# Layer 1 edge pipeline: separate loads and semaphores for radial features and edge vectors, and matmuls issued one group earlier

A Trainium2 kernel in raw Bass, reviewed for correctness before it was run.

## The reference

~~~python
import numpy as np
import jax
import jax.numpy as jnp
def _softmax(x, axis=-1):
    return jax.nn.softmax(x, axis=axis)
def _gelu(x):
    return jax.nn.gelu(x, approximate=True)
def _silu(x):
    return jax.nn.silu(x)
def _sigmoid(x):
    return jax.nn.sigmoid(x)
def _layernorm(x, axis=-1, eps=1e-05):
    m = jnp.mean(x, axis=axis, keepdims=True)
    v = jnp.var(x, axis=axis, keepdims=True)
    return (x - m) / jnp.sqrt(v + eps)
def _scatter_add(tgt, idx, src, axis=0):
    return tgt.at[idx].add(src)
def _segment_sum(src, seg, n):
    return jax.ops.segment_sum(src, seg, n)
kernel_name = 'mk_gnn_preln_d2_gnn_r16_b1b9ad'
def setup_inputs(seed: int=0):
    np.random.seed(seed)
    _w = jnp.asarray
    def _rec_inputs():
        import jax
        import jax.numpy as jnp
        _gk = jax.random.key(seed)
        x = -0.0005121 + 1.001 * jax.random.normal(jax.random.fold_in(_gk, 1), (6250, 160), jnp.float32)
        src = jax.random.randint(jax.random.fold_in(_gk, 2), (200000,), 0, 6250, jnp.int32)
        dst = jnp.minimum((6250 * jax.random.uniform(jax.random.fold_in(_gk, 3), (200000,)) ** 2.0).astype(jnp.int32), 99999)
        _o = jnp.argsort(dst, stable=True)
        src = src[_o]
        dst = dst[_o]
        edge_attr_16 = jax.random.uniform(jax.random.fold_in(_gk, 12), (200000, 16), jnp.float32, 0.0, 1)
        edge_attr_4 = 0.000898722 + 1.00012 * jax.random.normal(jax.random.fold_in(_gk, 13), (200000, 4), jnp.float32)
        node_vec1 = jax.random.uniform(jax.random.fold_in(_gk, 15), (6250, 1), jnp.float32, 0.0, 1)
        return (x, src, dst, edge_attr_16, edge_attr_4, node_vec1)
    x, src, dst, edge_attr_16, edge_attr_4, node_vec1 = _rec_inputs()
    def _L0_gnn_setup():
        import jax, jax.numpy as jnp
        import numpy as np
        N, E = (1250, 20000)
        CS, CV = (64, 32)
        AS_, AV, H = (16, 8, 4)
        NB = 16
        SQRT3 = 1.7320508075688772
        SQRT2 = 1.4142135623730951
        EPS = 1e-05
        def _cg_tp(s, v, y0, y1, w_ss, w_sv, w_vs, w_vv0, w_vv1):
            out_s = jnp.concatenate([w_ss * s * y0[:, None], w_vv0 * (jnp.einsum('eci,ei->ec', v, y1) / SQRT3)], axis=-1)
            out_v = jnp.concatenate([(w_sv * s)[:, :, None] * y1[:, None, :], (w_vs * jnp.ones_like(v[..., 0]))[..., None] * v * y0[:, None, None], (w_vv1 * jnp.ones_like(v[..., 0]))[..., None] * (jnp.cross(v, y1[:, None, :]) / SQRT2)], axis=1)
            return (out_s, out_v)
        def _equiv_layernorm(s, v, gamma_s, beta_s, gamma_v):
            mu = jnp.mean(s, axis=-1, keepdims=True)
            var = jnp.var(s, axis=-1, keepdims=True)
            s_n = (s - mu) * jax.lax.rsqrt(var + EPS) * gamma_s + beta_s
            rms = jnp.sqrt(jnp.mean(jnp.sum(v * v, axis=-1), axis=-1, keepdims=True) + EPS)
            v_n = v / rms[..., None] * gamma_v[None, :, None]
            return (s_n, v_n)
        key = jax.random.key(seed)
        ks = jax.random.split(key, 26)
        def rn(k, shape, fan):
            return jax.random.normal(k, shape, jnp.float32) / np.sqrt(fan)
        D1S, D1V = (CS + CV, CS + 2 * CV)
        WN = 2 * CS + 3 * CV
        inp = {'node': jax.random.normal(ks[0], (N, CS + 3 * CV), jnp.float32), 'edge_index': jax.random.randint(ks[1], (2, E), 0, N, jnp.int64 if jax.config.jax_enable_x64 else jnp.int32), 'rbf': jax.random.uniform(ks[2], (E, NB), jnp.float32), 'rsh': jax.random.normal(ks[3], (E, 4), jnp.float32), 'gamma_s': jnp.ones((CS,), jnp.float32), 'beta_s': jnp.zeros((CS,), jnp.float32), 'gamma_v': jnp.ones((CV,), jnp.float32), 'Ws_src': rn(ks[4], (CS, CS), CS), 'Wv_src': rn(ks[5], (CV, CV), CV), 'Ws_dst': rn(ks[6], (CS, CS), CS), 'Wv_dst': rn(ks[7], (CV, CV), CV), 'W_rbf': rn(ks[8], (NB, WN), NB), 'W_alpha': rn(ks[9], (D1S, H * AS_), D1S), 'alpha_dot': rn(ks[10], (1, H, AS_), AS_), 'Ws_val': rn(ks[11], (D1S, CS), D1S), 'Wv_val': rn(ks[12], (D1V, CV), D1V), 'Wg': rn(ks[13], (CS, CV), CS), 'w2_ss': rn(ks[14], (CS,), 1), 'w2_sv': rn(ks[15], (CS,), 1), 'w2_vs': rn(ks[16], (CV,), 1), 'w2_vv0': rn(ks[17], (CV,), 1), 'w2_vv1': rn(ks[18], (CV,), 1), 'Ws_vlin': rn(ks[19], (D1S, H * AS_), D1S), 'Wv_vlin': rn(ks[20], (D1V, H * AV), D1V), 'Wps': rn(ks[21], (H * AS_, CS), H * AS_), 'Wpv': rn(ks[22], (H * AV, CV), H * AV)}
        return inp
    _L0_gnn_all = _L0_gnn_setup()
    _L0_gnn_in = {k: v for k, v in _L0_gnn_all.items() if k in ('gamma_s', 'beta_s', 'gamma_v', 'Ws_src', 'Wv_src', 'Ws_dst', 'Wv_dst', 'W_rbf', 'W_alpha', 'alpha_dot', 'Ws_val', 'Wv_val', 'Wg', 'w2_ss', 'w2_sv', 'w2_vs', 'w2_vv0', 'w2_vv1', 'Ws_vlin', 'Wv_vlin', 'Wps', 'Wpv')}
    del _L0_gnn_all
    def _L1_gnn_setup():
        import jax, jax.numpy as jnp
        import numpy as np
        N = 1250
        E = 20000
        MUL0 = 64
        MUL1 = 32
        FC_IN = 16
        FC_H = 64
        WNUM = 192
        key = jax.random.key(seed)
        ks = jax.random.split(key, 16)
        return {'x': jax.random.normal(ks[0], (N, MUL0 + 3 * MUL1), jnp.float32), 'node_attr': jnp.ones((N, 1), jnp.float32), 'edge_scalars': jax.random.normal(ks[1], (E, FC_IN), jnp.float32), 'edge_attr_sh': jax.random.normal(ks[2], (E, 4), jnp.float32), 'edge_src': jax.random.randint(ks[3], (E,), 0, N), 'edge_dst': jax.random.randint(ks[4], (E,), 0, N), 'Wfc1': jax.random.normal(ks[5], (FC_IN, FC_H), jnp.float32), 'Wfc2': jax.random.normal(ks[6], (FC_H, WNUM), jnp.float32), 'Wsc0': jax.random.normal(ks[7], (MUL0, MUL0), jnp.float32), 'Wsc1': jax.random.normal(ks[8], (MUL1, MUL1), jnp.float32), 'Wl1_0': jax.random.normal(ks[9], (MUL0, MUL0), jnp.float32), 'Wl1_1': jax.random.normal(ks[10], (MUL1, MUL1), jnp.float32), 'Wl2_s': jax.random.normal(ks[11], (MUL0 + MUL1, MUL0), jnp.float32), 'Wl2_v': jax.random.normal(ks[12], (MUL0 + MUL1, MUL1), jnp.float32), 'Wa': 0.1 * jax.random.normal(ks[13], (MUL0 + MUL1, 1), jnp.float32)}
    _L1_gnn_all = _L1_gnn_setup()
    _L1_gnn_in = {k: v for k, v in _L1_gnn_all.items() if k in ('Wfc1', 'Wfc2', 'Wsc0', 'Wsc1', 'Wl1_0', 'Wl1_1', 'Wl2_s', 'Wl2_v', 'Wa')}
    del _L1_gnn_all
    return {'x': x, 'src': src, 'dst': dst, 'edge_attr_16': edge_attr_16, 'edge_attr_4': edge_attr_4, 'node_vec1': node_vec1, 'L0_gnn_gamma_s': _L0_gnn_in['gamma_s'], 'L0_gnn_beta_s': _L0_gnn_in['beta_s'], 'L0_gnn_gamma_v': _L0_gnn_in['gamma_v'], 'L0_gnn_Ws_src': _L0_gnn_in['Ws_src'], 'L0_gnn_Wv_src': _L0_gnn_in['Wv_src'], 'L0_gnn_Ws_dst': _L0_gnn_in['Ws_dst'], 'L0_gnn_Wv_dst': _L0_gnn_in['Wv_dst'], 'L0_gnn_W_rbf': _L0_gnn_in['W_rbf'], 'L0_gnn_W_alpha': _L0_gnn_in['W_alpha'], 'L0_gnn_alpha_dot': _L0_gnn_in['alpha_dot'], 'L0_gnn_Ws_val': _L0_gnn_in['Ws_val'], 'L0_gnn_Wv_val': _L0_gnn_in['Wv_val'], 'L0_gnn_Wg': _L0_gnn_in['Wg'], 'L0_gnn_w2_ss': _L0_gnn_in['w2_ss'], 'L0_gnn_w2_sv': _L0_gnn_in['w2_sv'], 'L0_gnn_w2_vs': _L0_gnn_in['w2_vs'], 'L0_gnn_w2_vv0': _L0_gnn_in['w2_vv0'], 'L0_gnn_w2_vv1': _L0_gnn_in['w2_vv1'], 'L0_gnn_Ws_vlin': _L0_gnn_in['Ws_vlin'], 'L0_gnn_Wv_vlin': _L0_gnn_in['Wv_vlin'], 'L0_gnn_Wps': _L0_gnn_in['Wps'], 'L0_gnn_Wpv': _L0_gnn_in['Wpv'], 'L1_gnn_Wfc1': _L1_gnn_in['Wfc1'], 'L1_gnn_Wfc2': _L1_gnn_in['Wfc2'], 'L1_gnn_Wsc0': _L1_gnn_in['Wsc0'], 'L1_gnn_Wsc1': _L1_gnn_in['Wsc1'], 'L1_gnn_Wl1_0': _L1_gnn_in['Wl1_0'], 'L1_gnn_Wl1_1': _L1_gnn_in['Wl1_1'], 'L1_gnn_Wl2_s': _L1_gnn_in['Wl2_s'], 'L1_gnn_Wl2_v': _L1_gnn_in['Wl2_v'], 'L1_gnn_Wa': _L1_gnn_in['Wa']}
def reference(x, src, dst, edge_attr_16, edge_attr_4, node_vec1, L0_gnn_gamma_s, L0_gnn_beta_s, L0_gnn_gamma_v, L0_gnn_Ws_src, L0_gnn_Wv_src, L0_gnn_Ws_dst, L0_gnn_Wv_dst, L0_gnn_W_rbf, L0_gnn_W_alpha, L0_gnn_alpha_dot, L0_gnn_Ws_val, L0_gnn_Wv_val, L0_gnn_Wg, L0_gnn_w2_ss, L0_gnn_w2_sv, L0_gnn_w2_vs, L0_gnn_w2_vv0, L0_gnn_w2_vv1, L0_gnn_Ws_vlin, L0_gnn_Wv_vlin, L0_gnn_Wps, L0_gnn_Wpv, L1_gnn_Wfc1, L1_gnn_Wfc2, L1_gnn_Wsc0, L1_gnn_Wsc1, L1_gnn_Wl1_0, L1_gnn_Wl1_1, L1_gnn_Wl2_s, L1_gnn_Wl2_v, L1_gnn_Wa):
    import jax
    import jax.numpy as jnp
    def _L0_gnn_ref(node, rbf, rsh, gamma_s, beta_s, gamma_v, Ws_src, Wv_src, Ws_dst, Wv_dst, W_rbf, W_alpha, alpha_dot, Ws_val, Wv_val, Wg, w2_ss, w2_sv, w2_vs, w2_vv0, w2_vv1, Ws_vlin, Wv_vlin, Wps, Wpv, edge_index):
        import jax, jax.numpy as jnp
        import numpy as np
        N, E = (1250, 20000)
        CS, CV = (64, 32)
        AS_, AV, H = (16, 8, 4)
        NB = 16
        SQRT3 = 1.7320508075688772
        SQRT2 = 1.4142135623730951
        EPS = 1e-05
        def _cg_tp(s, v, y0, y1, w_ss, w_sv, w_vs, w_vv0, w_vv1):
            out_s = jnp.concatenate([w_ss * s * y0[:, None], w_vv0 * (jnp.einsum('eci,ei->ec', v, y1) / SQRT3)], axis=-1)
            out_v = jnp.concatenate([(w_sv * s)[:, :, None] * y1[:, None, :], (w_vs * jnp.ones_like(v[..., 0]))[..., None] * v * y0[:, None, None], (w_vv1 * jnp.ones_like(v[..., 0]))[..., None] * (jnp.cross(v, y1[:, None, :]) / SQRT2)], axis=1)
            return (out_s, out_v)
        def _equiv_layernorm(s, v, gamma_s, beta_s, gamma_v):
            mu = jnp.mean(s, axis=-1, keepdims=True)
            var = jnp.var(s, axis=-1, keepdims=True)
            s_n = (s - mu) * jax.lax.rsqrt(var + EPS) * gamma_s + beta_s
            rms = jnp.sqrt(jnp.mean(jnp.sum(v * v, axis=-1), axis=-1, keepdims=True) + EPS)
            v_n = v / rms[..., None] * gamma_v[None, :, None]
            return (s_n, v_n)
        n = node.shape[0]
        e = rsh.shape[0]
        s = node[:, :CS]
        v = node[:, CS:].reshape(n, CV, 3)
        s_n, v_n = _equiv_layernorm(s, v, gamma_s, beta_s, gamma_v)
        src, dst = (edge_index[0], edge_index[1])
        msg_s = (s_n @ Ws_src)[src] + (s_n @ Ws_dst)[dst]
        msg_v = jnp.einsum('ncx,cd->ndx', v_n, Wv_src)[src] + jnp.einsum('ncx,cd->ndx', v_n, Wv_dst)[dst]
        y0, y1 = (rsh[:, 0], rsh[:, 1:4])
        w1 = rbf @ W_rbf
        m1_s, m1_v = _cg_tp(msg_s, msg_v, y0, y1, w1[:, :CS], w1[:, CS:2 * CS], w1[:, 2 * CS:2 * CS + CV], w1[:, 2 * CS + CV:2 * CS + 2 * CV], w1[:, 2 * CS + 2 * CV:])
        a = (m1_s @ W_alpha).reshape(e, H, AS_)
        a = jnp.where(a > 0, a, 0.2 * a)
        a = jnp.sum(a * alpha_dot, axis=-1, keepdims=True)
        amax = jax.ops.segment_max(a, dst, num_segments=n)
        amax = jnp.where(jnp.isfinite(amax), amax, 0.0)
        ex = jnp.exp(a - amax[dst])
        den = jax.ops.segment_sum(ex, dst, num_segments=n)
        alpha = ex / (den[dst] + 1e-16)
        val_s = m1_s @ Ws_val
        val_v = jnp.einsum('ecx,cd->edx', m1_v, Wv_val)
        val_v = val_v * jax.nn.sigmoid(val_s @ Wg)[..., None]
        val_s = jax.nn.sigmoid(val_s)
        m2_s, m2_v = _cg_tp(val_s, val_v, y0, y1, w2_ss, w2_sv, w2_vs, w2_vv0, w2_vv1)
        hs = (m2_s @ Ws_vlin).reshape(e, H, AS_)
        hv = jnp.einsum('ecx,cd->edx', m2_v, Wv_vlin).reshape(e, H, AV, 3)
        h = jnp.concatenate([hs, hv.reshape(e, H, AV * 3)], axis=-1)
        agg = jax.ops.segment_sum(alpha * h, dst, num_segments=n)
        agg_s = agg[:, :, :AS_].reshape(n, H * AS_)
        agg_v = agg[:, :, AS_:].reshape(n, H * AV, 3)
        out = node + jnp.concatenate([agg_s @ Wps, jnp.einsum('ncx,cd->ndx', agg_v, Wpv).reshape(n, CV * 3)], axis=-1)
        return out
    def _L1_gnn_ref(x, node_attr, edge_scalars, edge_attr_sh, edge_src, edge_dst, Wfc1, Wfc2, Wsc0, Wsc1, Wl1_0, Wl1_1, Wl2_s, Wl2_v, Wa):
        import jax, jax.numpy as jnp
        import numpy as np
        N = 1250
        E = 20000
        MUL0 = 64
        MUL1 = 32
        FC_IN = 16
        FC_H = 64
        WNUM = 192
        n = x.shape[0]
        x0 = x[:, :MUL0]
        x1 = x[:, MUL0:].reshape(n, MUL1, 3)
        a = node_attr
        h = jax.nn.silu(edge_scalars @ (Wfc1 / jnp.sqrt(jnp.float32(FC_IN))))
        w = h @ (Wfc2 / jnp.sqrt(jnp.float32(FC_H)))
        w0 = w[:, :64]
        w1 = w[:, 64:128]
        w2 = w[:, 128:160]
        w3 = w[:, 160:192]
        inv8 = 1.0 / jnp.sqrt(jnp.float32(MUL0))
        inv32 = 1.0 / jnp.sqrt(jnp.float32(MUL1))
        sc = jnp.concatenate([x0 @ Wsc0 * a * inv8, (jnp.einsum('num,uv->nvm', x1, Wsc1) * a[..., None] * inv32).reshape(n, 3 * MUL1)], axis=1)
        f0 = x0 @ Wl1_0 * a * inv8
        f1 = jnp.einsum('num,uv->nvm', x1, Wl1_1) * a[..., None] * inv32
        e0 = f0[edge_src]
        e1 = f1[edge_src]
        sh0 = edge_attr_sh[:, :1]
        sh1 = edge_attr_sh[:, 1:4]
        mid0 = w0 * e0 * sh0
        mid1 = w3 * jnp.einsum('eum,em->eu', e1, sh1) / jnp.sqrt(3.0)
        mid2 = w1[:, :, None] * e0[:, :, None] * sh1[:, None, :]
        mid3 = w2[:, :, None] * e1 * sh0[:, :, None]
        cnt = jnp.clip(jax.ops.segment_sum(jnp.ones(edge_dst.shape, x.dtype), edge_dst, num_segments=n), 1.0)
        def smean(v):
            s = jax.ops.segment_sum(v, edge_dst, num_segments=n)
            return s / cnt.reshape((n,) + (1,) * (v.ndim - 1))
        n0, n1 = (smean(mid0), smean(mid1))
        n2, n3 = (smean(mid2), smean(mid3))
        scal = jnp.concatenate([n0, n1], axis=1)
        vec = jnp.concatenate([n2, n3], axis=1)
        inv96 = 1.0 / jnp.sqrt(jnp.float32(MUL0 + MUL1))
        alpha = scal @ Wa * a * inv96
        out_s = scal @ Wl2_s * a * inv96
        out_v = jnp.einsum('num,uv->nvm', vec, Wl2_v) * a[..., None] * inv96
        conv = jnp.concatenate([out_s, out_v.reshape(n, 3 * MUL1)], axis=1)
        return sc + alpha * conv
    edge_index = jnp.stack([src, dst])
    h = jnp.maximum(_layernorm(x, axis=-1), 0.0)
    x = x + _L0_gnn_ref(h, edge_attr_16, edge_attr_4, L0_gnn_gamma_s, L0_gnn_beta_s, L0_gnn_gamma_v, L0_gnn_Ws_src, L0_gnn_Wv_src, L0_gnn_Ws_dst, L0_gnn_Wv_dst, L0_gnn_W_rbf, L0_gnn_W_alpha, L0_gnn_alpha_dot, L0_gnn_Ws_val, L0_gnn_Wv_val, L0_gnn_Wg, L0_gnn_w2_ss, L0_gnn_w2_sv, L0_gnn_w2_vs, L0_gnn_w2_vv0, L0_gnn_w2_vv1, L0_gnn_Ws_vlin, L0_gnn_Wv_vlin, L0_gnn_Wps, L0_gnn_Wpv, edge_index)
    h = jnp.maximum(_layernorm(x, axis=-1), 0.0)
    x = x + _L1_gnn_ref(h, node_vec1, edge_attr_16, edge_attr_4, src, dst, L1_gnn_Wfc1, L1_gnn_Wfc2, L1_gnn_Wsc0, L1_gnn_Wsc1, L1_gnn_Wl1_0, L1_gnn_Wl1_1, L1_gnn_Wl2_s, L1_gnn_Wl2_v, L1_gnn_Wa)
    return x
_drawn_inputs = setup_inputs
def setup_inputs(seed=0):
    import zlib
    import numpy as np
    out = dict(_drawn_inputs(seed))
    spreads = {'L0_gnn_gamma_s': (1.0, 0.6), 'L0_gnn_beta_s': (0.0, 0.8), 'L0_gnn_gamma_v': (1.0, 0.6)}
    factors = {'L0_gnn_w2_vv1': 2.802,
     'L1_gnn_Wfc1': 8.0,
     'L1_gnn_Wfc2': 8.0,
     'L1_gnn_Wl1_0': 8.0,
     'L1_gnn_Wl1_1': 8.0,
     'L1_gnn_Wl2_s': 8.0,
     'L1_gnn_Wl2_v': 8.0,
     'L1_gnn_Wa': 8.0,
     'L1_gnn_Wsc0': 64.0,
     'L1_gnn_Wsc1': 64.0}
    for name, (base, spread) in spreads.items():
        noise = np.random.default_rng([zlib.crc32(name.encode()), seed]).standard_normal(out[name].shape)
        drawn = base * np.exp(spread * noise) if base else spread * noise
        out[name] = jnp.asarray(drawn.astype(out[name].dtype))
    for name, factor in factors.items():
        out[name] = (out[name] * factor).astype(out[name].dtype)
    return out
~~~

## The kernel before

This version passed the check below.

Parts that the change does not touch are left out, as marked.

~~~python
import math
from contextlib import ExitStack
import numpy as np
import concourse.bass as bass
from concourse import mybir
F32 = mybir.dt.float32
I32 = mybir.dt.int32
ALU = mybir.AluOpType
ACT = mybir.ActivationFunctionType
AX = mybir.AxisListType
P = 128
N_NODES, N_EDGES = 6250, 200000
CS, CV, NB, HEADS, AS, AV = 64, 32, 16, 4, 16, 8
D = CS + 3 * CV
TILES = 4
GE = TILES * P
NG = -(-N_EDGES // GE)
NG_PAD = 392
GROUP_ROWS = 98
NT = -(-N_NODES // P)
CH = 7
NCH = NT // CH
NODES_PAD = NT * P
STATE_ROWS = 50 * P
HW = 1 + AS + 3 * AV
SW = HEADS * (1 + HW)
QW = CS + 1 + 3 * CV + 1
LEAST = -1e30
EPS = 1e-5
R2, R3 = 1 / math.sqrt(2.0), 1 / math.sqrt(3.0)
MAX_W = 50 * NG_PAD
PAIRS = NG_PAD // 2
SUM = CS + 3 * CV + 3 * CS + 3 * CV
# ... lines 34 to 53 left out
def program(nc, ctx, A, out):
    def sb(name, shape, dt=F32):
        return ctx.enter_context(nc.sbuf_tensor(name, shape, dt))
    def sem(name):
        return ctx.enter_context(nc.semaphore(name))
    def dram(name, shape, dt=F32):
        return nc.dram_tensor(name, shape, dt, kind="Internal").ap()
# ... lines 61 to 83 left out
    def sb0(name, shape, dt=F32):
        return lx.enter_context(nc.sbuf_tensor(name, shape, dt))
# ... lines 86 to 94 left out
    psum = [ctx.enter_context(nc.psum_tensor(f"bank_pair_{i}", [P, 1024], F32)) for i in range(4)]
    def heads(ap):
        return ap.rearrange("p (h c) -> p h c", h=HEADS)
    with ExitStack() as sx:
        def tmp(name, shape, dt=F32):
            return sx.enter_context(nc.sbuf_tensor(name, shape, dt))
# ... lines 101 to 119 left out
        with nc.Block() as block:
            @block.sync
            def _(sp):
# ... lines 123 to 203 left out
                sp.dma_start(row[:], group_dram.rearrange("k g -> (k g)").unsqueeze(0).rearrange("o (k g) -> o k g", k=2)).then_inc(s_row, 16)
                sp.dma_start(least_bc[:], group_dram[0, :].partition_broadcast(P)).then_inc(s_meta, 16)
                sp.wait_ge(s_init, 1)
                for i in range(5):
# ... lines 208 to 212 left out
            def _(pool):
# ... lines 214 to 217 left out
                pool.affine_select(out=ident[:], in_=ident[:], compare_op=ALU.not_equal, fill=1.0, base=0,
                                   pattern=[[-1, P]], channel_multiplier=1).then_inc(s_ident, 1)
                pool.tensor_copy(iota_row[:], iota_i[:]).then_inc(s_ident, 1)
                pool.tensor_copy(iota_col[:], iota_ci[:]).then_inc(s_ident, 1)
            @block.tensor
            def _(pe):
                pe.wait_ge(s_load, n_load[0])
                nc.tensor.matmul(psum[0][0:64, 0:32], val_t[:, 0:64], wg[:], start=True, stop=True)
                nc.tensor.matmul(psum[0][0:96, 512:544], val_t[:, 64:160], wg[:], start=True, stop=True).then_inc(s_gate, 1)
            @block.vector
            def _(dve):
# ... lines 229 to 297 left out
    def project_act(act, it, both, S):
        act.wait_ge(S["tr"], it + 1)
        nc.scalar.activation(S["nts"][:], psum[0][0:64, 0:CH * P], ACT.Copy)
        nc.scalar.activation(S["ntv"][:], psum[1][0:96, 0:CH * P], ACT.Copy).then_inc(S["trc"], 1)
        for t in range(CH):
            bank = psum[2 + t % 2]
# ... lines 304 to 310 left out
    with ExitStack() as sx:
        def tmp(name, shape, dt=F32):
            return sx.enter_context(nc.sbuf_tensor(name, shape, dt))
# ... lines 314 to 320 left out
        S = {n: sem("n0_" + n) for n in ("x", "var", "std", "node", "tr", "trc", "pj", "pjc", "ch", "tick", "out")}
# ... lines 322 to 425 left out
def mid_use(slot, use):
    return use if slot == 1 else use - 1
def group_of(ap, g):
    return ap[g] if isinstance(g, int) else ap[bass.ds(g, 1)].squeeze(0)
def layer0(nc, ctx, A, K):
# ... lines 431 to 434 left out
    s = {n: ctx.enter_context(nc.semaphore("l0_" + n)) for n in (
# ... lines 436 to 442 left out
    with ExitStack() as sx:
        def tmp(name, shape, dt=F32):
            return sx.enter_context(nc.sbuf_tensor(name, shape, dt))
# ... lines 446 to 469 left out
        M = {"at_node": at_node, "to_node": to_node, "iota_row": iota_row, "dst_more": tmp("dst_more", [P, GE], I32),
# ... lines 471 to 491 left out
        with nc.Block() as block:
            @block.sync
            def _(sp):
                def load_edge(g, slot):
                    for k in range(4):
                        rows = slice(NB * k, NB * k + NB)
                        sp.dma_start(rbf4[slot][rows, :], group_of(A["rbf"], g)).then_inc(s[f"edge{slot}"], 16)
                        sp.dma_start(y16[slot][rows, :], group_of(A["y"], g)[k, :].partition_broadcast(NB)).then_inc(s[f"edge{slot}"], 16)
                def load_dst(g, slot):
                    sp.dma_start(dst_bc[slot][:], group_of(A["dst_rows"], g).partition_broadcast(P)).then_inc(s[f"dst{slot}"], 16)
                def load_more_dst(g, w):
                    wait_apart(sp, s["more_at"], w, s["tick_s"])
                    sp.dma_start(M["dst_more"][:], group_of(A["dst_rows"], g).partition_broadcast(P)).then_inc(s["more_dst"], 16)
                def step(g, slot, use, now, mid, late):
                    if now:
# ... lines 507 to 509 left out
                        else:
                            wait_apart(sp, s["scaled"], g, s["tick_s"])
                        load_edge(g + 1, 1 - slot)
                        if mid:
                            wait_apart(sp, s["at_node"], g, s["tick_s"])
                        load_dst(g + 1, 1 - slot)
                        if late:
                            wait_apart(sp, s["value_block"], g * 5 - 5, s["tick_s"])
                        y = group_of(A["y"], g)
                        sp.dma_start(y_all[slot][:], y.partition_broadcast(P)).then_inc(s[f"wide{slot}"], 16)
# ... lines 520 to 525 left out
                total = sp.value_load(window_from[0:1, NG:NG + 1], min_val=1, max_val=MAX_W)
                wait_apart(sp, s["state_out"], total * 16 + 16, s["tick_s"])
                sp.wait_ge(s[f"dst{NG % 2}"], 16 * (NG // 2 + 1))
            @block.gpsimd
            def _(pool):
                def wait(sm, value):
                    wait_apart(pool, sm, value, s["tick"])
                def gather(g, slot, use, fresh):
                    if not fresh:
                        wait(s[f"got{slot}"], use * 128)
                    pool.tensor_copy(idx[slot][:], idx_all[:, bass.ds(g, 1), :].rearrange("p a c -> p (a c)")).then_inc(s["indexed"], 1)
                    wait(s["indexed"], g + 1)
                    if not fresh:
                        wait(s["summed"], g - 1)
# ... lines 540 to 673 left out
            def _(act):
# ... lines 675 to 683 left out
                def step(g, slot, use, now, mid, late):
# ... lines 685 to 707 left out
                    if now:
                        act.wait_ge(s["message"], g + 1)
                        nc.scalar.activation(th[:], messages[:, :, 96:192], ACT.Tanh, scale=0.5).then_inc(s["tanh"], 1)
                        nc.scalar.activation(rl[:], messages[:, :, 192:256], ACT.Relu, scale=0.8).then_inc(s["relu"], 1)
                        act.wait_ge(s["tanh"], g + 1)
                        nc.scalar.activation(gated[slot][:, :, 96:128], th[:, :, 0:32], ACT.Copy, bias=1.0)
                        nc.scalar.activation(gated[slot][:, :, 128:256].rearrange("p t (k c) -> p t k c", k=4),
# ... lines 715 to 720 left out
            def _(dve):
# ... lines 722 to 753 left out
                def step(g, slot, use, now, mid, late):
# ... lines 755 to 793 left out
                    if now:
                        dve.wait_ge(s["tanh"], g + 1)
                        dve.tensor_scalar(gates[:], th[:, :, 64:96], 1.0, None, ALU.add).then_inc(s["gate"], 1)
                        dve.wait_ge(s["gate"], g + 1)
# ... lines 798 to 813 left out
                schedule(step)(dve)
def window_rows(nc, sp, g, mid, late, window_from, least_i, table, st_in, st_out, s, load_more_dst=None):
    def row_of(q, steps):
        at = slice(q, q + 1) if isinstance(q, int) else bass.ds(q, 1)
        least = sp.value_load(least_i[0:1, at], min_val=0, max_val=N_NODES)
        return nc.s_assert_within(least + steps * P, 0, STATE_ROWS - P)
    def load(w, row):
        wait_apart(sp, s["state_out"], w * 16 + 16, s["tick_s"])
        sp.dma_start(st_in[:], table[bass.ds(row, P), :]).then_inc(s["state_in"], 16)
    def store(w, row):
        wait_apart(sp, s["merged"], w + 2, s["tick_s"])
        sp.dma_start(table[bass.ds(row, P), :], st_out[:]).then_inc(s["state_out"], 16)
    if late:
# ... lines 827 to 840 left out
def relate(pool, wait, g, K, s, M):
    at = slice(g, g + 1) if isinstance(g, int) else bass.ds(g, 1)
    least = K["least_bc"][:, at]
    pool.tensor_tensor(M["rel"][:], M["dst_f"][:], least.broadcast_to([P, TILES]), ALU.subtract)
    pool.tensor_tensor(M["first_node"][:], K["iota_col"][:], least, ALU.add).then_inc(s["related"], 1)
def masks(pool, M, slot, dst_bc, done_at, done):
    if dst_bc is not None:
# ... lines 848 to 851 left out
def first_masks(pool, wait, g, K, s, M, slot, late, dst_bc):
    at = slice(g, g + 1) if isinstance(g, int) else bass.ds(g, 1)
    if late:
        wait(s["window_sum"], first_window(pool, K["window_from"], g - 1) + 1)
    pool.tensor_copy(M["dst_f"][:], K["idx_all"][:, at, TILES:2 * TILES].rearrange("p a c -> p (a c)")).then_inc(s["dst_taken"], 1)
    wait(s["dst_taken"], g + 1)
    relate(pool, wait, g, K, s, M)
# ... lines 859 to 861 left out
def more_masks(pool, wait, g, K, s, M, slot, dst_rows):
# ... lines 863 to 865 left out
    def more(w):
        wait(s["window_sum"], w + 1)
        if dst_rows is not None:
            wait(s["more_dst"], w * 16 + 16)
        pool.tensor_copy(M["dst_f"][:], K["idx_all"][:, at, TILES:2 * TILES].rearrange("p a c -> p (a c)")).then_inc(s["more_step"], 1)
        wait(s["more_step"], w * 4 + 2)
        least = K["least_bc"][:, at]
        pool.tensor_tensor(M["rel"][:], M["dst_f"][:], least.broadcast_to([P, TILES]), ALU.subtract)
        pool.tensor_tensor(M["first_node"][:], K["iota_col"][:], least, ALU.add).then_inc(s["more_step"], 1)
        wait(s["more_step"], w * 4 + 3)
        pool.tensor_tensor(M["rel"][:], M["rel"][:], M["down"][:].broadcast_to([P, TILES]), ALU.subtract)
# ... lines 877 to 890 left out
def node1(nc, ctx, A, K):
    keep, ident, psum, state, attr = (K[n] for n in ("keep", "ident", "psum", "state", "attr"))
    chunk_rows, normalize, project_pe, project_act = (K[n] for n in ("chunk_rows", "normalize", "project_pe", "project_act"))
    with ExitStack() as sx:
        def tmp(name, shape, dt=F32):
            return sx.enter_context(nc.sbuf_tensor(name, shape, dt))
# ... lines 897 to 909 left out
        S = {n: ctx.enter_context(nc.semaphore("n1_" + n)) for n in (
# ... lines 911 to 913 left out
        with nc.Block() as block:
            @block.sync
            def _(sp):
                with sp.Fori(0, NCH) as it:
                    sp.dma_start(st[:], chunk_rows(state[0:NODES_PAD, :], it)).then_inc(S["x"], 16)
                    sp.wait_ge(S["f"], it + 1)
                    sp.dma_start(chunk_rows(K["f_tab"], it), f_out[:]).then_inc(S["out"], 16)
                    wait_apart(sp, S["out"], it * 16 + 16, S["tick"])
            @block.vector
# ... lines 923 to 956 left out
            def _(act):
                with act.Fori(0, NCH) as it:
                    act.wait_ge(S["at"], it + 1)
                    nc.scalar.activation(agg_ta[:], psum[0][:, 0:CH * P], ACT.Copy)
                    nc.scalar.activation(agg_tb[:], psum[1][0:CV, 0:CH * P], ACT.Copy).then_inc(S["atc"], 1)
                    for t in range(CH):
                        act.wait_ge(S["res"], it * CH + t + 1)
                        nc.scalar.activation(res[:, t, :], psum[2 + t % 2][:, 0:D], ACT.Copy).then_inc(S["resc"], 1)
                    act.wait_ge(S["var"], it + 1)
                    nc.scalar.activation(stats[:, 1, :], stats[:, 1, :], ACT.Sqrt).then_inc(S["std"], 1)
                    project_act(act, it, both, S)
            @block.tensor
            def _(pe):
                with pe.Fori(0, NCH) as it:
                    pe.wait_ge(S["agg"], it + 1)
                    for t in range(CH):
                        c = slice(t * P, (t + 1) * P)
                        nc.tensor.transpose(psum[0][:, c], agg[:, t, 0:P], ident[:])
                        last = nc.tensor.transpose(psum[1][0:CV, c], agg[:, t, P:D], ident[:])
                    last.then_inc(S["at"], 1)
                    pe.wait_ge(S["atc"], it + 1)
                    for t in range(CH):
                        c = slice(t * P, (t + 1) * P)
                        if t >= 2:
                            pe.wait_ge(S["resc"], it * CH + t - 1)
                        nc.tensor.matmul(psum[2 + t % 2][:, 0:D], agg_ta[:, c], K["w_out_a"][:], start=True, stop=False)
                        nc.tensor.matmul(psum[2 + t % 2][:, 0:D], agg_tb[:, c], K["w_out_b"][:], start=False,
                                         stop=True).then_inc(S["res"], 1)
                    project_pe(pe, it, node, K["w_n1s"], K["w_n1v"], S)
def by_fours(step):
    def run(eng):
        for g in range(4):
            step(0, g)
        with eng.Fori(1, NG_PAD // 4 - 1) as i:
            for k in range(4):
                step(i, k)
        for k in range(4):
            step(NG_PAD // 4 - 1, k)
    return run
def at_pair(q):
    return slice(q, q + 1) if isinstance(q, int) else bass.ds(q, 1)
def more_of_pair(eng, more_from, q):
    return (eng.value_load(more_from[0:1, at_pair(q)], min_val=0, max_val=MAX_W),
            eng.value_load(more_from[0:1, at_pair(q + 1)], min_val=0, max_val=MAX_W))
def layer1(nc, ctx, A, K):
    idx_all, least_bc, least_i, iota_row, iota_col, psum, f_tab, total = (K[n] for n in (
        "idx_all", "least_bc", "least_i", "iota_row", "iota_col", "psum", "f_tab", "total"))
    s = {n: ctx.enter_context(nc.semaphore("l1_" + n)) for n in (
        "load0", "load1", "load2", "load3", "got0", "got1", "indexed", "raw", "tanh", "hidden", "weight",
        "by_y0", "first_half", "product", "value", "window_sum", "pair_sum", "merged", "more_masks", "more_sum", "more_added",
        "zeroed", "meta", "step", "tick", "tick_s", "tick_v", "tick_p", "span", "more_step")}
    with ExitStack() as sx:
        def tmp(name, shape, dt=F32):
            return sx.enter_context(nc.sbuf_tensor(name, shape, dt))
        val = [tmp(f"val{i}", [P, TILES, SUM1]) for i in range(4)]
        slot0 = tmp("slot0", [P, NG_PAD * TILES])
        low = tmp("low", [P, PAIRS])
        low_ring = tmp("low_ring", [P, PAIRS])
        here = tmp("here", [P, PAIRS])
        after = tmp("after", [P, PAIRS])
        block_i = tmp("block_i", [1, PAIRS], I32)
        more_from = tmp("more_from", [1, PAIRS + 1], I32)
        steps = tmp("steps", [P, 64])
        with ExitStack() as tx:
            def brief(name, shape, dt=F32):
                return tx.enter_context(nc.sbuf_tensor(name, shape, dt))
            ring = brief("ring", [P, NG_PAD * TILES])
            ring_i = brief("ring_i", [P, NG_PAD * TILES], I32)
            low_i = brief("low_i", [P, PAIRS], I32)
            pair_row = brief("pair_row", [1, 2, PAIRS])
            span_i = brief("span_i", [1, PAIRS], I32)
            scan_a = brief("scan_a1", [1, PAIRS])
            scan_b = brief("scan_b1", [1, PAIRS])
            with nc.Block() as block:
                @block.gpsimd
                def _(pool):
                    pool.memset(total[:, 0:12, :], 0.0)
                    for v in val:
                        pool.memset(v[:, :, SUM:SUM1], 1.0)
# ... lines 1036 to 1039 left out
                def _(dve):
                    chain = Chain(dve, s["step"], 25)
                    chain.begin(0)
                    dve.wait_ge(s["zeroed"], 2)
                    tiles = idx_all[:, :, TILES:2 * TILES]
                    by_group = "p (g t) -> p g t"
                    chain.step(dve.tensor_copy(slot0[:].rearrange(by_group, t=TILES), tiles))
                    chain.step(dve.tensor_copy(ring_i[:].rearrange(by_group, t=TILES), tiles))
                    chain.step(dve.tensor_scalar(ring_i[:], ring_i[:], P - 1, None, ALU.bitwise_and))
                    chain.step(dve.tensor_copy(ring[:], ring_i[:]))
                    ends = least_bc[:].rearrange("p (q k) -> p q k", k=2)
                    chain.step(dve.tensor_tensor(low[:], ends[:, :, 0], ends[:, :, 1], ALU.min))
                    low8 = low[:].unsqueeze(2).broadcast_to([P, PAIRS, 2 * TILES])
# ... lines 1053 to 1059 left out
                    chain.step(dve.tensor_copy(low_ring[:], low_i[:]))
                    dve.tensor_scalar(here[:], low_ring[:], iota_col[:, 0:1], None, ALU.is_le)
                    chain.step(dve.tensor_scalar(after[:], low_ring[:], iota_col[:, 0:1], None, ALU.is_gt))
                    rows = K["ends"][:].rearrange("o k (q h) -> o k q h", h=2)
                    dve.tensor_tensor(pair_row[:, 0, :], rows[:, 0, :, 0], rows[:, 0, :, 1], ALU.min)
# ... lines 1065 to 1080 left out
                    dve.tensor_copy(more_from[:, 1:PAIRS + 1], b[:])
                    dve.memset(total[:, 12:NT + 1, :], 0.0).then_inc(s["meta"], 1)
                    dve.wait_ge(s["meta"], 1)
                    chain.end()
        idx = [tmp(f"idx1{i}", [P, TILES], I32) for i in range(2)]
        got = [tmp(f"gotf{i}", [P, TILES, D]) for i in range(2)]
        rbf = [tmp(f"rbf{i}", [NB, GE]) for i in range(2)]
        y_edge = [tmp(f"y_edge{i}", [P, TILES, 4]) for i in range(4)]
        th = [tmp(f"th1{i}", [P, 256]) for i in range(2)]
        hid = [tmp(f"hid{i}", [P, 256]) for i in range(2)]
        pre = tmp("pre", [P, TILES, 320])
        to_node = [tmp(f"to_node1{i}", [P, TILES, P]) for i in range(2)]
        to_more = pre[:].rearrange("p t c -> p (t c)")[:, 0:2 * TILES * P].rearrange("p (t n) -> p t n", n=P)
        rel = tmp("rel1", [P, 2, TILES])
        near = tmp("near", [P, 2, TILES])
        past = tmp("past", [P, 2, TILES])
        raw = [psum[0][:, 512 * i:512 * i + 256] for i in range(2)]
        weights = [psum[1 + i][:].rearrange("p (t c) -> p t c", t=TILES) for i in range(2)]
        win = [psum[3][:, 512 * i:512 * i + SUM1] for i in range(2)]
        def tile_dst(g, n):
            return bass.ds(g * TILES, n * TILES)
        with nc.Block() as block:
            @block.sync
            def _(sp):
                def load(i, k):
                    g = i * 4 + k
                    sp.dma_start(rbf[k % 2][:], group_of(A["rbf"], g)).then_inc(s[f"load{k}"], 16)
                    sp.dma_start(y_edge[k][:], group_of(A["y_edge"], g)).then_inc(s[f"load{k}"], 16)
                def step(i, k):
                    g = i * 4 + k
                    if isinstance(g, int) and g < 2:
                        if g == 0:
                            load(0, 0)
                            load(0, 1)
                    else:
                        wait_apart(sp, s["value"], g - 1, s["tick_s"])
                        wait_apart(sp, s["by_y0"], g - 1, s["tick_s"])
                    if not (isinstance(g, int) and g + 2 >= NG_PAD):
                        wait_apart(sp, s["raw"], g + 1, s["tick_s"])
                        load(i + (k + 2) // 4, (k + 2) % 4)
                by_fours(step)(sp)
            @block.gpsimd
            def _(pool):
                def gather(i, k, steady):
                    g = i * 4 + k
                    if steady:
                        wait_apart(pool, s[f"got{k % 2}"], i * 128 + k // 2 * 64, s["tick"])
                    pool.tensor_copy(idx[k % 2][:], idx_all[:, bass.ds(g, 1), 0:TILES].rearrange("p a c -> p (a c)")).then_inc(s["indexed"], 1)
                    wait_apart(pool, s["indexed"], g + 1, s["tick"])
                    if steady:
                        wait_apart(pool, s["product"], g - 1, s["tick"])
                    for t in range(TILES):
                        pool.indirect_dma_start(
                            out=got[k % 2][:, t, :], out_offset=None, in_=f_tab[:, :],
                            in_offset=bass.IndirectOffsetOnAxis(ap=idx[k % 2][:, t:t + 1], axis=0)
                        ).then_inc(s[f"got{k % 2}"], 16)
                def step(i, k):
                    g = i * 4 + k
                    fixed = isinstance(g, int)
                    if fixed and g == 0:
                        gather(0, 0, False)
                    if not (fixed and g + 1 >= NG_PAD):
                        gather(i + (k + 1) // 4, (k + 1) % 4, not (fixed and g == 0))
                by_fours(step)(pool)
            @block.tensor
            def _(pe):
                def make_raw(i, k):
                    pe.wait_ge(s[f"load{k}"], i * 32 + 32)
                    nc.tensor.matmul(raw[k % 2][0:64, :], K["w_fc1"][:], rbf[k % 2][:, 0:256], start=True, stop=True)
                    nc.tensor.matmul(raw[k % 2][64:128, :], K["w_fc1"][:], rbf[k % 2][:, 256:512], start=True,
                                     stop=True).then_inc(s["raw"], 1)
                def make_weights(i, k):
                    g = i * 4 + k
                    pe.wait_ge(s["hidden"], g + 1)
                    if not (isinstance(g, int) and g < 2):
                        pe.wait_ge(s["product"], g - 1)
                    for t in (0, 2, 1, 3):
                        r = slice(64 * (t // 2), 64 * (t // 2) + 64)
                        last = nc.tensor.matmul(weights[k % 2][:, t, 0:192], hid[k % 2][r, P * (t % 2):P * (t % 2) + P],
                                                K["w_fc2"][r, :], start=True, stop=True)
                    last.then_inc(s["weight"], 1)
                def sum_window(i, k):
                    g, q = i * 4 + k, i * 2 + k // 2
                    if k % 2 == 0 and not (isinstance(q, int) and q < 2):
                        pe.wait_ge(s["merged"], q - 1)
                    pe.wait_ge(s["value"], g + 1)
                    pe.wait_ge(s["by_y0"], g + 1)
                    for t in range(TILES):
                        last = nc.tensor.matmul(win[k // 2], to_node[k % 2][:, t, :], val[k][:, t, :],
                                                start=k % 2 == 0 and t == 0, stop=k % 2 == 1 and t == TILES - 1)
                    last.then_inc(s["window_sum"], 1)
                def more_of(i, k):
                    q, half = i * 2 + k // 2, k // 2
                    first, end = more_of_pair(pe, more_from, q)
                    with pe.If(first < end):
                        with pe.Fori(first, end) as w:
                            pe.wait_ge(s["more_masks"], w + 1)
                            for t in range(2 * TILES):
                                last = nc.tensor.matmul(win[half], to_more[:, t, :], val[2 * half + t // TILES][:, t % TILES, :],
                                                        start=t == 0, stop=t == 2 * TILES - 1)
                            last.then_inc(s["more_sum"], 1)
                            wait_apart(pe, s["more_added"], w + 1, s["tick_p"])
                def step(i, k):
                    g = i * 4 + k
                    fixed = isinstance(g, int)
                    if fixed and g == 0:
                        make_raw(0, 0)
                        make_raw(0, 1)
                    make_weights(i, k)
                    if not (fixed and g + 2 >= NG_PAD):
                        make_raw(i + (k + 2) // 4, (k + 2) % 4)
                    if not (fixed and g == 0):
                        sum_window(i + (k + 3) // 4 - 1, (k + 3) % 4)
                    if k % 2 == 1 and not (fixed and g < 2):
                        more_of(i + (k + 2) // 4 - 1, (k + 2) % 4)
                    if fixed and g == NG_PAD - 1:
                        sum_window(i, k)
                        more_of(i, k)
                by_fours(step)(pe)
            @block.scalar
            def _(act):
                def squash(i, k):
                    g = i * 4 + k
                    act.wait_ge(s["raw"], g + 1)
                    nc.scalar.activation(th[k % 2][:], raw[k % 2], ACT.Tanh, scale=0.125).then_inc(s["tanh"], 1)
                def by_y0(i, k):
                    g = i * 4 + k
                    act.wait_ge(s["first_half"], g + 1)
                    if not (isinstance(g, int) and g < 4):
                        act.wait_ge(s["window_sum"], g - 3)
                    for t in range(TILES):
                        last = nc.scalar.activation(val[k][:, t, 0:D], pre[:, t, 0:D], ACT.Copy,
                                                    scale=y_edge[k][:, t, 0:1])
                    last.then_inc(s["by_y0"], 1)
                def step(i, k):
                    g = i * 4 + k
                    fixed = isinstance(g, int)
                    if fixed and g == 0:
                        squash(0, 0)
                        squash(0, 1)
                    if not (fixed and g + 2 >= NG_PAD):
                        squash(i + (k + 2) // 4, (k + 2) % 4)
                    by_y0(i, k)
                by_fours(step)(act)
            @block.vector
            def _(dve):
                def make_hidden(i, k):
                    g = i * 4 + k
                    dve.wait_ge(s["tanh"], g + 1)
                    dve.scalar_tensor_tensor(hid[k % 2][:], th[k % 2][:], 1.0, raw[k % 2], ALU.add, ALU.mult).then_inc(s["hidden"], 1)
                def products(i, k):
                    g = i * 4 + k
                    early = isinstance(g, int) and g < 2
                    if not early:
                        dve.wait_ge(s["window_sum"], g - 1)
                    dve.tensor_tensor(to_node[k % 2][:], iota_row[:].unsqueeze(1).broadcast_to([P, TILES, P]),
                                      slot0[:, tile_dst(g, 1)].unsqueeze(2).broadcast_to([P, TILES, P]), ALU.is_equal)
                    w, e, o = weights[k % 2], got[k % 2], pre
                    dve.wait_ge(s["weight"], g + 1)
                    dve.wait_ge(s[f"got{k % 2}"], i * 128 + k // 2 * 64 + 64)
                    if not (isinstance(g, int) and g == 0):
                        dve.wait_ge(s["by_y0"], g)
                        dve.wait_ge(s["value"], g)
                    by_x = [P, TILES, 3, CV]
                    scal = o[:].rearrange("p t (k c) -> p t k c", k=2)
                    dve.tensor_tensor(scal[:, :, :, 0:CS], w[:, :, 0:2 * CS].rearrange("p t (k c) -> p t k c", k=2),
                                      e[:, :, 0:CS].unsqueeze(2).broadcast_to([P, TILES, 2, CS]), ALU.mult)
                    vec_in = e[:, :, CS:D].rearrange("p t (x c) -> p t x c", x=3)
                    dve.tensor_tensor(o[:, :, CS:D].rearrange("p t (x c) -> p t x c", x=3),
                                      w[:, :, 128:160].unsqueeze(2).broadcast_to(by_x), vec_in, ALU.mult).then_inc(s["first_half"], 1)
                    dve.tensor_tensor(o[:, :, D + CS:2 * D].rearrange("p t (x c) -> p t x c", x=3),
                                      w[:, :, 160:192].unsqueeze(2).broadcast_to(by_x), vec_in, ALU.mult).then_inc(s["product"], 1)
                    dve.wait_ge(s["product"], g + 1)
                    if not (isinstance(g, int) and g < 4):
                        dve.wait_ge(s["window_sum"], g - 3)
                    dve.wait_ge(s[f"load{k}"], i * 32 + 32)
                    y = y_edge[k][:, :, 1:4].unsqueeze(3)
                    dve.tensor_tensor(val[k][:, :, D:D + 3 * CS].rearrange("p t (x c) -> p t x c", x=3),
                                      o[:, :, D:D + CS].unsqueeze(2).broadcast_to([P, TILES, 3, CS]),
                                      y.broadcast_to([P, TILES, 3, CS]), ALU.mult)
                    dve.tensor_tensor(val[k][:, :, D + 3 * CS:SUM].rearrange("p t (x c) -> p t x c", x=3),
                                      o[:, :, D + CS:2 * D].rearrange("p t (x c) -> p t x c", x=3),
                                      y.broadcast_to(by_x), ALU.mult).then_inc(s["value"], 1)
                def add_window(half, q, row):
                    parts = ((here, row), (after, row + 1))
                    for n, (mask, b) in enumerate(parts):
                        to = total[:, bass.ds(b, 1), :].rearrange("p a c -> p (a c)")
                        last = dve.scalar_tensor_tensor(to, win[half], mask[:, at_pair(q)], to, ALU.mult, ALU.add)
                    return last
                def merge(i, k, y0_done):
                    q, half = i * 2 + k // 2, k // 2
                    row = dve.value_load(block_i[0:1, at_pair(q)], min_val=0, max_val=NT - 1)
                    dve.wait_ge(s["window_sum"], q * 2 + 2)
                    if not (isinstance(q, int) and q == 0):
                        dve.wait_ge(s["merged"], q)
                    add_window(half, q, row).then_inc(s["merged"], 1)
                    first, end = more_of_pair(dve, more_from, q)
                    with dve.If(first < end):
                        wait_apart(dve, s["merged"], q + 1, s["tick_v"])
                        with dve.Fori(first, end) as w:
                            more(half, q, row, first, w, y0_done)
                def more(half, q, row, first, w, y0_done):
                    done = w * 8
                    nth = nc.s_assert_within(w - first + 1, 0, 63)
                    def settled(instruction, n):
                        instruction.then_inc(s["more_step"], 1)
                        dve.wait_ge(s["more_step"], done + n)
                    settled(dve.tensor_scalar(rel[:], idx_all[:, bass.ds(q * 2, 2), TILES:2 * TILES], low[:, at_pair(q)],
                                              steps[:, bass.ds(nth, 1)], ALU.subtract, ALU.subtract), 1)
                    settled(dve.tensor_scalar(near[:], rel[:], float(P), None, ALU.is_lt), 2)
# ... lines 1291 to 1296 left out
                    dve.wait_ge(s["by_y0"], y0_done)
                    dve.tensor_tensor(to_more, iota_row[:].unsqueeze(1).broadcast_to([P, 2 * TILES, P]),
                                      rel[:].rearrange("p g t -> p (g t)").unsqueeze(2).broadcast_to([P, 2 * TILES, P]), ALU.is_equal).then_inc(s["more_masks"], 1)
                    dve.wait_ge(s["more_sum"], w + 1)
                    add_window(half, q, nc.s_assert_within(row + nth, 0, NT - 1)).then_inc(s["more_added"], 1)
                    wait_apart(dve, s["more_added"], w + 1, s["tick_v"])
                def step(i, k):
                    g = i * 4 + k
                    fixed = isinstance(g, int)
                    if fixed and g == 0:
                        make_hidden(0, 0)
                    if not (fixed and g + 1 >= NG_PAD):
                        make_hidden(i + (k + 1) // 4, (k + 1) % 4)
                    products(i, k)
                    if k % 2 == 1 and not (fixed and g < 2):
                        merge(i + (k + 2) // 4 - 1, (k + 2) % 4, g + 1)
                    if fixed and g == NG_PAD - 1:
                        merge(i, k, g + 1)
                by_fours(step)(dve)
def node2(nc, ctx, A, K, out):
    keep, total, attr, ident, psum, w_last = (K[n] for n in ("keep", "total", "attr", "ident", "psum", "w_last"))
    with ExitStack() as sx:
        def tmp(name, shape, dt=F32):
            return sx.enter_context(nc.sbuf_tensor(name, shape, dt))
        S = {n: ctx.enter_context(nc.semaphore("n2_" + n)) for n in (
# ... lines 1322 to 1327 left out
        rows_of = (P, P, P, SUM - 3 * P)
        pT = [psum[0][:, 512 * i:512 * i + 512].rearrange("p (j n) -> p j n", j=4) for i in range(2)]
        pQ = [psum[1][:, 512 * i:512 * i + QW - 1] for i in range(2)]
        with nc.Block() as block:
            @block.sync
# ... lines 1333 to 1339 left out
            def _(pe):
                def turn(t):
                    if t >= 2:
                        pe.wait_ge(S["turned_copied"], t - 1)
                    for j, n in enumerate(rows_of):
                        last = nc.tensor.transpose(pT[t % 2][0:n, j, :], total[:, t, P * j:P * j + n], ident[:])
                    last.then_inc(S["turned"], 1)
                def apply(t):
# ... lines 1348 to 1403 left out
def kernel(**inputs):
# ... lines 1405 to 1431 left out
    ins = {n[3:]: nc.dram_tensor(n, v.shape, mybir.dt.from_np(v.dtype), kind="ExternalInput").ap() for n, v in arrays.items()}
    out = nc.dram_tensor("out", (NODES_PAD, D), F32, kind="ExternalOutput").ap()
# ... lines 1434 to 1436 left out
~~~

## The change

The change deepens the layer 1 software pipeline by one group. PE now issues `make_weights` for group g+1 and `make_raw` for group g+3 during step g, so the weights are ready when DVE starts its products. The radial features only need their two-slot buffer freed by `raw`, so their load is split from the `y_edge` load and runs three groups ahead under its own semaphores `rbf0`/`rbf1`. The `y_edge` load stays two groups ahead under `y0` to `y3`, and the unused `least_i` is dropped.

~~~diff
--- before.py
+++ after.py
@@ -998,12 +998,12 @@
 def more_of_pair(eng, more_from, q):
     return (eng.value_load(more_from[0:1, at_pair(q)], min_val=0, max_val=MAX_W),
             eng.value_load(more_from[0:1, at_pair(q + 1)], min_val=0, max_val=MAX_W))
 def layer1(nc, ctx, A, K):
-    idx_all, least_bc, least_i, iota_row, iota_col, psum, f_tab, total = (K[n] for n in (
-        "idx_all", "least_bc", "least_i", "iota_row", "iota_col", "psum", "f_tab", "total"))
+    idx_all, least_bc, iota_row, iota_col, psum, f_tab, total = (K[n] for n in (
+        "idx_all", "least_bc", "iota_row", "iota_col", "psum", "f_tab", "total"))
     s = {n: ctx.enter_context(nc.semaphore("l1_" + n)) for n in (
-        "load0", "load1", "load2", "load3", "got0", "got1", "indexed", "raw", "tanh", "hidden", "weight",
+        "rbf0", "rbf1", "y0", "y1", "y2", "y3", "got0", "got1", "indexed", "raw", "tanh", "hidden", "weight",
         "by_y0", "first_half", "product", "value", "window_sum", "pair_sum", "merged", "more_masks", "more_sum", "more_added",
         "zeroed", "meta", "step", "tick", "tick_s", "tick_v", "tick_p", "span", "more_step")}
     with ExitStack() as sx:
         def tmp(name, shape, dt=F32):
@@ -1101,24 +1101,29 @@
             return bass.ds(g * TILES, n * TILES)
         with nc.Block() as block:
             @block.sync
             def _(sp):
-                def load(i, k):
-                    g = i * 4 + k
-                    sp.dma_start(rbf[k % 2][:], group_of(A["rbf"], g)).then_inc(s[f"load{k}"], 16)
-                    sp.dma_start(y_edge[k][:], group_of(A["y_edge"], g)).then_inc(s[f"load{k}"], 16)
+                def load_rbf(i, k):
+                    sp.dma_start(rbf[k % 2][:], group_of(A["rbf"], i * 4 + k)).then_inc(s[f"rbf{k % 2}"], 16)
+                def load_y(i, k):
+                    sp.dma_start(y_edge[k][:], group_of(A["y_edge"], i * 4 + k)).then_inc(s[f"y{k}"], 16)
                 def step(i, k):
                     g = i * 4 + k
-                    if isinstance(g, int) and g < 2:
-                        if g == 0:
-                            load(0, 0)
-                            load(0, 1)
-                    else:
+                    fixed = isinstance(g, int)
+                    if fixed and g == 0:
+                        for n in range(2):
+                            load_rbf(0, n)
+                            load_y(0, n)
+                        wait_apart(sp, s["raw"], 1, s["tick_s"])
+                        load_rbf(0, 2)
+                    if not (fixed and g + 3 >= NG_PAD):
+                        wait_apart(sp, s["raw"], g + 2, s["tick_s"])
+                        load_rbf(i + (k + 3) // 4, (k + 3) % 4)
+                    if not (fixed and g < 2):
                         wait_apart(sp, s["value"], g - 1, s["tick_s"])
                         wait_apart(sp, s["by_y0"], g - 1, s["tick_s"])
-                    if not (isinstance(g, int) and g + 2 >= NG_PAD):
-                        wait_apart(sp, s["raw"], g + 1, s["tick_s"])
-                        load(i + (k + 2) // 4, (k + 2) % 4)
+                    if not (fixed and g + 2 >= NG_PAD):
+                        load_y(i + (k + 2) // 4, (k + 2) % 4)
                 by_fours(step)(sp)
             @block.gpsimd
             def _(pool):
                 def gather(i, k, steady):
@@ -1144,9 +1149,9 @@
                 by_fours(step)(pool)
             @block.tensor
             def _(pe):
                 def make_raw(i, k):
-                    pe.wait_ge(s[f"load{k}"], i * 32 + 32)
+                    pe.wait_ge(s[f"rbf{k % 2}"], i * 32 + k // 2 * 16 + 16)
                     nc.tensor.matmul(raw[k % 2][0:64, :], K["w_fc1"][:], rbf[k % 2][:, 0:256], start=True, stop=True)
                     nc.tensor.matmul(raw[k % 2][64:128, :], K["w_fc1"][:], rbf[k % 2][:, 256:512], start=True,
                                      stop=True).then_inc(s["raw"], 1)
                 def make_weights(i, k):
@@ -1185,11 +1190,14 @@
                     fixed = isinstance(g, int)
                     if fixed and g == 0:
                         make_raw(0, 0)
                         make_raw(0, 1)
-                    make_weights(i, k)
-                    if not (fixed and g + 2 >= NG_PAD):
-                        make_raw(i + (k + 2) // 4, (k + 2) % 4)
+                        make_weights(0, 0)
+                        make_raw(0, 2)
+                    if not (fixed and g + 1 >= NG_PAD):
+                        make_weights(i + (k + 1) // 4, (k + 1) % 4)
+                    if not (fixed and g + 3 >= NG_PAD):
+                        make_raw(i + (k + 3) // 4, (k + 3) % 4)
                     if not (fixed and g == 0):
                         sum_window(i + (k + 3) // 4 - 1, (k + 3) % 4)
                     if k % 2 == 1 and not (fixed and g < 2):
                         more_of(i + (k + 2) // 4 - 1, (k + 2) % 4)
@@ -1252,9 +1260,9 @@
                                       w[:, :, 160:192].unsqueeze(2).broadcast_to(by_x), vec_in, ALU.mult).then_inc(s["product"], 1)
                     dve.wait_ge(s["product"], g + 1)
                     if not (isinstance(g, int) and g < 4):
                         dve.wait_ge(s["window_sum"], g - 3)
-                    dve.wait_ge(s[f"load{k}"], i * 32 + 32)
+                    dve.wait_ge(s[f"y{k}"], i * 16 + 16)
                     y = y_edge[k][:, :, 1:4].unsqueeze(3)
                     dve.tensor_tensor(val[k][:, :, D:D + 3 * CS].rearrange("p t (x c) -> p t x c", x=3),
                                       o[:, :, D:D + CS].unsqueeze(2).broadcast_to([P, TILES, 3, CS]),
                                       y.broadcast_to([P, TILES, 3, CS]), ALU.mult)
~~~

## The check

The check is the build for the chip, then a run in the instruction-level simulator with its race detector on. The run must end, and the outputs must be finite and agree with the reference within bounds. The ways it can end:

A. it passes
B. a data race: two accesses to the same memory (SBUF, PSUM or DRAM) that nothing orders, a PSUM bank conflict among them
C. a semaphore race: a wait that different increments can meet, or an increment or clear that is not ordered with a wait and can change what the wait sees
D. deadlock or hang: instructions wait on each other for ever, whether the build finds the cycle, the simulator stops, or the run times out
E. NaN or inf turns up in an output or on the way
F. wrong values: finite, but they differ from the reference by more than the check allows
G. a read of memory that was never written or still holds another tile's data, or an access out of bounds
H. the build refuses the kernel: no space, an operand or instruction that the hardware rules do not allow, or a check of the builder such as low-precision accumulation
I. the chip stops the program with an error

## The review, before the run

**`y_edge[k]`, least trusted.** SP's `load_y` writes it. There are two readers: DVE for columns 1:4, and ACT in `by_y0` through `scale=y_edge[k][:, t, 0:1]`.

DVE has the new wait `dve.wait_ge(s[f"y{k}"], i * 16 + 16)`. ACT waits only for `first_half >= g + 1` and, from g = 4, `window_sum >= g - 3`.

In the old version the ACT read was ordered by a chain. `make_raw(g)` waited for `load{k} >= i * 32 + 32`, which covered both the `rbf` and `y_edge` DMAs. From there the order ran raw, tanh, hidden, weight, `first_half`, `by_y0`.

Now `make_raw` waits only on `rbf{k % 2}`, so that chain says nothing about `y_edge`. DVE's own `y{k}` wait for group g stands after the instructions that increment `first_half` and `product`, so it cannot order `by_y0(g)`. The other waits before `first_half(g)` include `value >= g` and `by_y0 >= g`. They reach only the `y_edge` load of group g-1, in another slot with another semaphore.

Concretely for g = 0: SP issues rbf 0, y 0, rbf 1, y 1. `by_y0(0)` needs `first_half >= 1`, which needs `weight >= 1`, which needs only rbf 0 and rbf 1. Nothing on that path waits for `y0 >= 16`.

Issue order on the SP queue does not help. The Trainium skill's "DMA: Bandwidth & Descriptors" says that completion is not FIFO per issuing engine and that only the full semaphore count shows the data has landed.

Even granting queue order, the tail stays open. For most g, `window_sum >= g - 1` implies `raw(g+2)`, hence a later rbf DMA. For g = 390 and 391 there is no rbf load after the `y_edge` load.

The data will usually have landed, since the load is issued about two steps ahead. Values would then probably be right, but a detector that follows ordering should report the DMA write against the ACT read.

**`y_edge` reuse.** `load_y(g+2)` overwrites group g-2's slot after `value >= g - 1` and `by_y0 >= g - 1`. Both readers are finished. Safe.

**`rbf` slots.** `load_rbf(g+3)` waits `raw >= g + 2`, so group g+1's matmuls are done with that slot. Safe.

**`rbf` counts.** Group 4i is load 2i+1 on `rbf0`, giving 32i+16. Group 4i+2 gives 32i+32. This matches `i * 32 + k // 2 * 16 + 16`, and the odd groups follow the same way. Each semaphore has one DMA in flight, because the next load waits for the matmul that consumed the previous one. `y{k}` gets one load per i, so `i * 16 + 16` matches.

**`raw` PSUM, `th`, `hid`.** PE keeps the order weights(g), then raw(g+2). The hidden wait in weights(g) shows that tanh and hidden have finished with the `raw` bank and `th`. `make_hidden(g+2)` follows raw(g+2), so weights(g) has finished reading `hid`. Safe.

**`weights` banks.** `make_weights(g+1)` waits `product >= g`, so group g-1's readers are done with that pair of banks. Safe.

**Liveness.** The prologue runs raw 0, raw 1, weights 0, raw 2, weights 1, raw 3. SP supplies rbf 2 after `raw >= 1` and rbf 3 after `raw >= 2`. In steady state, weights(g+1) needs the hidden result DVE produces at the start of step g and the product of step g-1. `sum_window(g-1)` needs values from DVE step g-1. No cycle found, including through `more_of`. The last raw is issued at step 388 and the last weights at step 390.

**`val`, `to_node`, `pre`, `merged`.** Their waits are unchanged and still hold with PE ahead.

**Build.** Two more semaphores than before; SBUF and PSUM shapes are unchanged. A use of `least_i` in an omitted line would break the build, but none is visible.

**Numerics.** Same operations and same operands.

Chances: A 10%, B 83%, C 2%, D 2%, E 0.5%, F 0.5%, G 1%, H 1%, I 0%.

Forecast: B.

## The result

The version failed with a data race.

~~~text
RaceCondition: Single-core race (core 0)
READ(y_edge2) without proper synchronization with prior op WRITE(y_edge2) that updates l1_y2 to 1568, but this READ only waited on l1_y2 >= 1552. The prior op is SDMA packets on HWDGE queue of SP (qSPDynamicHW) engines 0,1,2,3,4,5,6,7,8,9,10,11,12,13,14,15 (#7232 on engine 0).
Prior Instruction I-5098 :  SP DMACopy out=[dt.float32@y_edge2_set:[[16, 128], [1, 16]]] in=[dt.float32@in_y_edge_set+798720:[[16, 128], [1, 16]]] queue=qSPDynamicHW mode=Copy oob_is_err=True cce_op=AluOpType.bypass single_packet=False ant_dge_precooked=True  update:S[l1_y2]+=16
Current Instruction I-6008 : ACT Activation wait:S[l1_window_sum]>=387 out=[dt.float32@val2_set:[[1796, 128], [1, 160]]] in=[dt.float32@pre_set:[[1280, 128], [1, 160]], 0, dt.float32@y_edge2_set:[[16, 128], [1, 1]], 0] func=ActivationFunctionType.Copy 
~~~

## The repair

A later version passed the same check. Against the failing version:

~~~diff
--- before.py
+++ after.py
@@ -1208,18 +1208,19 @@
             @block.scalar
             def _(act):
                 def squash(i, k):
                     g = i * 4 + k
                     act.wait_ge(s["raw"], g + 1)
                     nc.scalar.activation(th[k % 2][:], raw[k % 2], ACT.Tanh, scale=0.125).then_inc(s["tanh"], 1)
                 def by_y0(i, k):
                     g = i * 4 + k
                     act.wait_ge(s["first_half"], g + 1)
+                    act.wait_ge(s[f"y{k}"], i * 16 + 16)
                     if not (isinstance(g, int) and g < 4):
                         act.wait_ge(s["window_sum"], g - 3)
                     for t in range(TILES):
                         last = nc.scalar.activation(val[k][:, t, 0:D], pre[:, t, 0:D], ACT.Copy,
                                                     scale=y_edge[k][:, t, 0:1])
                     last.then_inc(s["by_y0"], 1)
                 def step(i, k):
                     g = i * 4 + k
                     fixed = isinstance(g, int)
~~~

## Why

**The fault.** `y_edge[k]` has two readers, and the change moved the load's wait for only one of them.

Before the change, `load` put the `rbf` and `y_edge` DMAs on one semaphore, and PE waited for both in `pe.wait_ge(s[f"load{k}"], i * 32 + 32)`. ACT's `by_y0` never named a load. It was ordered through `make_raw`, `tanh`, `hidden`, `weight` and `first_half`.

After the change, `make_raw` waits only on `rbf{k % 2}`. DVE got `dve.wait_ge(s[f"y{k}"], i * 16 + 16)`, but this stands after the instructions that raise `first_half` and `product`. `by_y0` waits for `first_half` and reads `scale=y_edge[k][:, t, 0:1]`. Nothing in that chain names the group's own `y_edge` DMA.

**The message, counted out.**
- The source offset 798720 is 390 × 2048, with 128 × 16 elements per group. So the write is `load_y` for g = 390, that is i = 97, k = 2, and it raises `l1_y2` to 98 × 16 = 1568.
- The read waits for `window_sum >= 387`, which is g - 3 for g = 390. Its output is at column 0 of `val2`, so it is the t = 0 activation of `by_y0`.
- The value 1552 is 96 × 16 + 16, DVE's wait for group 386, the slot's previous user. ACT inherits it through DVE's later increments of `first_half`.

**Why group 390.** In SP's step g - 1, `load_rbf` for group g + 2 follows `load_y(g)` in the queue. DVE waits for `window_sum >= g - 1` before `first_half(g)`. In PE's order that puts `make_raw` for g + 2, and its rbf wait, first.

So most groups have a later DMA on the same queue that ACT is known to follow. For g = 0 and g = 1 the covering loads are rbf 1 and rbf 2. For g = 390 the covering load would be rbf 392, which does not exist, because `g + 3 >= NG_PAD` stops the loads at 391. Group 390 is the first without cover.

This fits a detector that credits a later DMA on the same queue and engines. That reading is inferred; the message does not state the rule. By the same count group 391 is also uncovered, but no report shows it.

**The repair.** One line in `by_y0` does it: `act.wait_ge(s[f"y{k}"], i * 16 + 16)`. For group 390 it asks for 1568, exactly the write's value.

It is a cure and does not merely silence the report. Each `y{k}` gets one increment of 16 per i. The next load into the same slot waits for `value` and `by_y0` of the group that used it. No later load can therefore fill the count early, and 16 × (i + 1) means that group's data has landed.

It makes no cycle. `load_y(g)` waits only for `value` and `by_y0` up to g - 3, and for `raw`.

The DVE wait must stay, since DVE reads columns 1:4 without first waiting for `by_y0(g)`.

**Not involved.** The repair leaves alone the rbf waits and counts, the earlier issue of `make_weights` and `make_raw`, and the dropped `least_i`. All of them passed with the later version.

**Not settled.** No run shows output values for the failing version. The rbf DMA's final access pattern and engine count are not printed, so whether groups before 390 were truly ordered or merely not reported is open.

## On a chip

It could do harm: the Trainium skill's "DMA: Bandwidth & Descriptors" says only the full semaphore count shows that data has landed, and for group 390 ACT waits for no such count. A late load would scale group 390 by group 386's `y_edge` values, and if the edges fill the groups in order, which the omitted host code would show, 320 of that group's 512 slots are real edges (200000 - 390 × 512). The load is issued about two steps ahead, so a miss would probably be rare; not run on a chip.

## The review in hindsight

The forecast was right. The deciding step was to list both readers of `y_edge[k]`, and then to see that DVE's wait "stands after the instructions that increment `first_half` and `product`, so it cannot order `by_y0(g)`". The sentence on the tail, "For g = 390 and 391 there is no rbf load after the `y_edge` load", names the very group in the message.

One overstatement lies in the worked example. The review counted out g = 0 and wrote "Issue order on the SP queue does not help." For g = 0, y 0 precedes rbf 1 in the queue, and `make_weights(0, 0)` stands behind `make_raw(0, 1)`.

The page cited also says that a semaphore increment is a strongly ordered write, landing after every earlier write from that SDMA engine. Its warning concerns a later DMA on fewer engines than the earlier one. Where both run on all 16 engines from one queue, a later full count does, by that page, cover the earlier write; the rbf DMA's engine count is not printed.

The report came at group 390 and not at group 0, in line with that. Only the tail paragraph predicted the trip; the g = 0 case should have been held back as the weaker one.

## What to carry to other kernels

When a joint load semaphore is split, list every reader of each buffer on every engine and find the wait that now orders it; a reader that never named the semaphore may have relied on another engine's wait. A wait orders another engine only if it stands, directly or through a chain of waits, before an increment that engine waits for. Count the last trips separately: a later DMA that happens to cover a load in steady state is missing where the prefetch stops.
